# A change to a kernel

A Trainium2 kernel in raw Bass. Each change is traced through the code before it is run; then its result is given, and at the end why.

## The inputs

From the reference program:

~~~python
kernel_name = 'mk_vit_tower_d1_tok_img2048_r4_cd74d9'
~~~

The reference program's inputs, by name, type and shape:

~~~text
x: float32 [16, 256, 64, 2]
L0_tok_log_dt: float32 [256]
L0_tok_B_ri: float32 [256, 64, 2]
L0_tok_inv_A_real: float32 [256, 64]
L0_tok_A_imag: float32 [256, 64]
L0_attn_w_qkv: float32 [512, 1536]
L0_attn_b_qkv: float32 [1536]
L0_attn_pool_q: float32 [4, 512]
L0_attn_w_lm_qkv: float32 [512, 1536]
L0_attn_b_lm_qkv: float32 [1536]
L0_attn_w_lm_out: float32 [512, 512]
L0_attn_b_lm_out: float32 [512]
L0_attn_w_l2t_q: float32 [512, 512]
L0_attn_b_l2t_q: float32 [512]
L0_attn_w_l2t_out: float32 [512, 512]
L0_attn_b_l2t_out: float32 [512]
L0_attn_w_lm_kv: float32 [512, 1024]
L0_attn_b_lm_kv: float32 [1024]
L0_attn_w_out: float32 [512, 512]
L0_attn_b_out: float32 [512]
L0_attn_w_gate: float32 [512, 32]
L0_attn_b_gate: float32 [32]
L0_ffn_w_gate: float32 [2048, 512]
L0_ffn_w_up: float32 [2048, 512]
L0_ffn_w_down: float32 [512, 2048]
~~~

## The kernel

This version passes the check below. Parts that the changes do not touch are left out, as marked.

~~~python
import math
from contextlib import ExitStack, contextmanager
import concourse.bass as bass
import numpy as np
from concourse import mybir
ALU = mybir.AluOpType
ACT = mybir.ActivationFunctionType
AX = mybir.AxisListType
F32 = mybir.dt.float32
BF16 = mybir.dt.bfloat16
FP8 = mybir.dt.float8e4
U32 = mybir.dt.uint32
P = 128
BATCH = 16
TOK = 256
D = 512
NST = 64
H = 32
DH = 16
M = 4
S = 64
# ... lines 22 to 24 left out
I = 2048
KC = D // P
# ... lines 27 to 42 left out
def shape_constants():
# ... lines 44 to 49 left out
    rc = np.repeat(cos, 2, axis=1)
    rs = np.stack([-sin, sin], axis=-1).reshape(TOK, DH)
# ... lines 52 to 69 left out
    def __init__(self, eng, sem, per=0, turn=None):
        self.eng, self.sem, self.per, self.turn, self.n = eng, sem, per, turn, 0
# ... lines 72 to 81 left out
class PerTile:
    def __init__(self, sem, per=1):
        self.sem, self.per = sem, per
    def credit(self, eng):
        eng.sem_inc(self.sem, 2 * self.per)
    def upto(self, t, j=None):
        return t * self.per + (2 * self.per + (self.per if j is None else j))
    def done(self, t, back):
        return t * self.per + (3 - back) * self.per
def tokenizer(nc, A, consts_d, h_d):
# ... lines 92 to 94 left out
    with ctx:
        def sb(name, shape, dt=F32):
            return ctx.enter_context(nc.sbuf_tensor(name, shape, dt))
# ... lines 98 to 118 left out
        ps = [ctx.enter_context(nc.psum_tensor(f"tk_ps{i}", [P, 512], F32)) for i in range(8)]
# ... lines 120 to 122 left out
        def c(name):
            a, b = CAT[name]
            return cst[:, a:b]
        ident = c("ident")
# ... lines 127 to 152 left out
        def _(sp):
            sp.dma_start(cst[:], consts_d).then_inc(s_ld, 16)
            sp.dma_start(ldt[:], A["L0_tok_log_dt"].rearrange("(a p) -> p a", p=P)).then_inc(s_ld, 16)
            sp.dma_start(iar[:], A["L0_tok_inv_A_real"].rearrange("(a p) n -> p a n", p=P)).then_inc(s_ld, 16)
            sp.dma_start(aim[:], A["L0_tok_A_imag"].rearrange("(a p) n -> p a n", p=P)).then_inc(s_ld, 16)
            sp.dma_start(bri[:], A["L0_tok_B_ri"].rearrange("(a p) n r -> p a n r", p=P)).then_inc(s_ld, 16)
# ... lines 159 to 173 left out
        def _(act):
# ... lines 175 to 181 left out
            for k in range(2):
                act.wait_ge(s_tr, k + 1)
                act.activation(par[:, :, k * P:(k + 1) * P], ps[k][:].rearrange("p (q t) -> p q t", q=4),
                               ACT.Copy).then_inc(s_ev, 1)
            for k in range(16):
                ri, q, a = k // 8, (k % 8) // 2, k % 2
                act.wait_ge(s_tr, k + 3)
                act.activation(X[:, ri, 4 * q:4 * q + 4, a * P:(a + 1) * P],
                               ps[(k + 2) % 8][:].rearrange("p (q t) -> p q t", q=4), ACT.Copy).then_inc(s_ev, 1)
# ... lines 191 to 195 left out
            for w in range(2):
                act.wait_ge(s_wph, 2 + w)
                act.activation(W[:, w], W[:, w], ACT.Sin, scale=-TWO_PI, bias=tau[:, 1 + w:2 + w]).then_inc(s_wsn, 1)
# ... lines 199 to 388 left out
class PoolAttention:
    def __init__(self, nc, ctx, name):
        def sb(n, shape, dt=F32):
            return ctx.enter_context(nc.sbuf_tensor(f"{name}_{n}", shape, dt))
        def count(n, per=1):
            return PerTile(nc.alloc_semaphore(f"{name}_{n}"), per)
# ... lines 395 to 431 left out
    def tensor_transpose(self, pe, t, bank, ident):
        pe.wait_ge(self.prob.sem, self.prob.upto(t))
        pe.transpose(bank[:, P:2 * P], self.pa[:].rearrange("p b s -> p (b s)"), ident).then_inc(self.ptp.sem, 1)
# ... lines 435 to 440 left out
    def tensor_sums(self, pe, t, bank, v):
        pe.wait_ge(self.ptc.sem, self.ptc.upto(t))
        for c in range(KC):
            ins = pe.matmul(bank[:, c * 64:(c + 1) * 64], v[:, c * P:(c + 1) * P],
                            self.pT[:, :, 32 * c:32 * c + 32], start=True, stop=True)
        ins.then_inc(self.sums.sem, 1)
    def vector_pick(self, dve, t, bank, headm, out):
        dve.wait_ge(self.sums.sem, self.sums.upto(t))
        dve.wait_ge(self.lm.sem, self.lm.done(t, 1))
        dve.tensor_tensor(self.lmx[:].rearrange("p c b h m -> p (c b) h m"),
                          bank[:, 0:256].rearrange("p (c h m) -> p c h m", c=8, h=8),
                          headm[:, None, :, None].to_broadcast([P, 8, 8, M]), ALU.mult).then_inc(self.read.sem, 1)
        dve.wait_ge(self.read.sem, self.read.upto(t))
        for b in range(2):
            ins = dve.tensor_reduce(out(b), self.lmx[:, :, b].rearrange("p c h m -> p c m h"), AX.X, ALU.add)
        ins.then_inc(self.lm.sem, 1)
def attention_local(nc, A, K, h_s, q_s, k_s, v_s, o_s):
    ctx = ExitStack()
    with ctx:
        def sb(name, shape, dt=F32):
            return ctx.enter_context(nc.sbuf_tensor("al_" + name, shape, dt))
        def sem(name):
            return nc.alloc_semaphore("al_" + name)
        def count(name, per=1):
# ... lines 465 to 472 stand in the diff
        pq = sb("pq", [P, KC, M])
        pqs = sb("pqs", [P, KC, 8, M])
        kpar = sb("kpar", [P, 2])
        caus = sb("caus", [P, 8, S], BF16)
        hx = sb("hx", [P, 2, D])
        bn = sb("bn", [P, 2, 6])
        mv = sb("mv", [P, 2, 2])
        ve = sb("ve", [P, 2])
        y1 = sb("y1", [P, 2])
# ... lines 482 to 488 stand in the diff
        tg = sb("tg", [P, H])
        omg = sb("omg", [P, 2, H])
        v = sb("v", [P, 2, D])
        vbd = sb("vbd", [P, 2, 2, 4, KC, 2, DH + 1])
        qT = sb("qT", [P, 2, KC, P])
        kT = sb("kT", [P, 2, KC, P])
        kbd = sb("kbd", [P, KC, 2, 2, S])
        p = sb("p", [P, 4, 512])
        pT = sb("pT", [P, 4, 512])
        b_row, b_tmp = (x[0:1].rearrange("p g n -> p (g n)")[:, 0:3 * D + H] for x in (pT, p))
        mx = sb("mx", [P, H])
        rden = sb("rden", [P, H])
        rg = sb("rg", [P, H])
        o = sb("o", [P, 2, D + H])
        qwt, qv, qe, qq = (sb(n, [P, 3, D]) for n in ("qwt", "qv", "qe", "qq"))
        qeb, qinv, qback = sb("qeb", [P, 48], U32), sb("qinv", [P, 48]), sb("qback", [P, 48])
        ps = ctx.enter_context(nc.psum_tensor("al_ps", [P, 8, 512], F32))
        s_w = sem("s_w")
        s_wl = sem("s_wl")
        s_b3 = sem("s_b3")
# ... lines 509 to 516 stand in the diff
        sub_r = count("sub", 4)
        exp_r = count("exp", 4)
        pt_p = count("ptp", 4)
        pt_a = count("pta", 2)
        pt_d = count("ptd", 2)
        v_out, qk_out, o_out = ([count(f"{n}_out{T}", per) for T in range(2)] for n, per in (
            ("v", 16), ("qk", 32), ("o", 16)))
# ... lines 524 to 526 left out
        wq_in, wx_r, wv_r, we_r = count("wq_in", 48), count("wx"), count("wv"), count("we")
        wq_r, wt_p, wt_r = count("wq", 3), count("wtp", 3), count("wtr", 3)
        s_pw, s_pset_w = sem("s_pw"), sem("s_pset_w")
        att = PoolAttention(nc, ctx, "ap")
        def weight_sources(n):
            wg_, wu_, wd_ = A["L0_ffn_w_gate"], A["L0_ffn_w_up"], A["L0_ffn_w_down"]
            m = n % BATCH
            return (wg_[bass.ds(m * P, P), :], wu_[bass.ds(m * P, P), :],
                    wd_[bass.ds((m % 4) * P, P), bass.ds((m // 4) * D, D)])
        def weight_targets(n):
            return (K.wgT[:, :, bass.ds(n * P, P)], K.wuT[:, :, bass.ds(n * P, P)],
# ... lines 538 to 556 stand in the diff
            def weights(n):
                sp.wait_ge(wv_r.sem, wv_r.done(n, 1))
                for u, x in enumerate(weight_sources(n)):
                    sp.dma_start(qwt[:, u], x).then_inc(wq_in.sem, 16)
            weights(0)
# ... lines 562 to 601 stand in the diff
                    ins = pool.tensor_tensor(blocks(qv[:, u]), blocks(qwt[:, u]), spread(qinv[:, 16 * u:16 * u + 16]),
                                             ALU.mult)
                ins.then_inc(wv_r.sem, 1)
            def rounded(n, ls):
                pool.wait_ge(we_r.sem, we_r.upto(n))
                for u in range(3):
                    ls(pool.tensor_tensor(qv[:, u], qv[:, u], qe[:, u], ALU.add))
                    ls(pool.tensor_tensor(qv[:, u], qv[:, u], qe[:, u], ALU.subtract))
                    pool.wait_ge(wt_p.sem, wt_p.upto(n - 1, u + 1))
                    pool.tensor_tensor(blocks(qq[:, u]), blocks(qv[:, u]), spread(qback[:, 16 * u:16 * u + 16]),
# ... lines 612 to 663 stand in the diff
                    att.scalar_copy(act, t, ps[:, 7])
# ... lines 665 to 675 stand in the diff
            dve.memset(ones3[:], 1.0).then_inc(s_set, 1)
            dve.wait_ge(s_pset, 1)
            for T in range(2):
# ... lines 679 to 685 stand in the diff
            st(dve.tensor_tensor(pqs[:], pq[:, :, None, :].to_broadcast([P, KC, 8, M]),
# ... lines 687 to 698 stand in the diff
                ls.mark(dve.bn_aggr(mv[:, 0], bn[:, 0]))
# ... lines 700 to 724 stand in the diff
                block_exponents(dve, ls, qwt[:].rearrange("p u (k s) -> p (u k) s", s=QB), qeb[:], qinv[:], qback[:],
                                2, -2)
                ls.wait(ls.n)
                dve.sem_inc(wx_r.sem, 1)
            def binades(n, ls):
                dve.wait_ge(wv_r.sem, wv_r.upto(n))
                ls(dve.tensor_scalar(qe[:].bitcast(U32), qv[:].bitcast(U32), EXP_MASK, None, ALU.bitwise_and))
                ls.mark(dve.tensor_scalar(qe[:], qe[:], 1.0, ROUND / 2, ALU.max, ALU.mult))
                ls(dve.tensor_scalar(qv[:], qv[:], 6.0, -6.0, ALU.min, ALU.max))
# ... lines 734 to 742 stand in the diff
                for T in range(2):
                    t = i * 2 + T
                    dve.wait_ge(kT_r.sem, kT_r.upto(t))
                    dve.wait_ge(s_p.sem, s_p.done(t, 1))
                    for r in range(2):
                        ins = dve.tensor_scalar(kbd[:, :, :, r].rearrange("p c b s -> p (c b) s"),
# ... lines 749 to 754 stand in the diff
                    dve.wait_ge(pt_p.sem, pt_p.done(t, 1))
                    for g in range(4):
                        dve.tensor_tensor(p[:, g].rearrange("p (h s) -> p h s", s=S),
                                          ps[:, g].rearrange("p (h s) -> p h s", s=S),
# ... lines 759 to 770 stand in the diff
                    att.vector_pick(dve, t, ps[:, 7, 256:], c("headm"), lambda b: K.lmfT[
                        :, :, bass.ds(i * NL + (2 * T + b) * M, M)])
                    dve.wait_ge(pv_p.sem, pv_p.upto(t))
                    pv = ps[:, 0:2, 0:272].rearrange("p b (k r d) -> p b k r d", k=8, r=2)
                    for b in range(2):
                        ls.mark(dve.reciprocal(rden[:, 16 * b:16 * b + 16].rearrange("p (k r) -> p k r", r=2),
                                               pv[:, b, :, :, DH]))
# ... lines 778 to 781 left out
                    for g in range(4):
                        k0 = 4 * (g % 2)
                        ins = dve.tensor_tensor(
                            o[:, T, 0:D].rearrange("p (c g r d) -> p g c r d", c=KC, g=4, r=2)[:, g],
                            pv[:, g // 2, k0:k0 + 4, :, 0:DH],
                            rg[:, 8 * g:8 * g + 8].rearrange("p (c r) -> p c r", r=2)[:, :, :, None]
                            .to_broadcast([P, KC, 2, DH]), ALU.mult)
                    ins.then_inc(o_r.sem, 1)
# ... lines 790 to 847 stand in the diff
                            for g in range(4):
                                rows = slice(32 * g, 32 * g + 32)
                                ins = pe.matmul(ps[b * S:(b + 1) * S, g, k * P:(k + 1) * P],
                                                qT[rows, T, k, b * S:(b + 1) * S],
# ... lines 852 to 858 stand in the diff
                        for k in range(KC):
# ... lines 860 to 865 stand in the diff
                            pe.wait_ge(pt_d.sem, pt_d.upto(t, 1))
                        elif g == 2:
                            pe.wait_ge(pt_a.sem, pt_a.upto(t, 2))
                        elif g == 3:
                            pe.wait_ge(pt_d.sem, pt_d.upto(t, 2))
                        for k in range(KC):
                            for b in range(2):
                                kk = 4 * (g % 2) + k
                                ins = pe.matmul(ps[b * S:(b + 1) * S, g // 2, 34 * kk:34 * kk + 34],
                                                pT[:, g, k * P + b * S:k * P + (b + 1) * S],
# ... lines 876 to 886 stand in the diff
        def sb(name, shape, dt=F32):
            return ctx.enter_context(nc.sbuf_tensor("la_" + name, shape, dt))
# ... lines 889 to 891 left out
        ident = c("ident")
# ... lines 893 to 899 left out
        v = sb("v", [P, 2, H, DH + 1])
# ... lines 901 to 906 left out
        ps = ctx.enter_context(nc.psum_tensor("la_ps", [P, 8, 512], F32))
        s_w, s_w2 = sem("w_in"), sem("w2_in")
        s_set, s_qk_p, s_qk, s_kbd, s_v_p, s_v = (sem(n) for n in ("set", "qkp", "qkc", "kbdc", "vp", "vc"))
        s_s, s_mx, s_sub, s_exp, s_pt, s_pta, s_ptd, s_pv, s_rd, s_lo = (sem(n) for n in (
            "s", "mxc", "sub", "exp", "pt", "pta", "ptd", "pv", "rd", "loc"))
        s_lot, s_lotc, s_op, s_lm, s_qp, s_q = (sem(n) for n in ("lot", "lotc", "op", "lm", "qp", "qc"))
        block = ctx.enter_context(nc.Block())
        @block.sync
        def _(sp):
            sp.dma_start(w[:], A["L0_attn_w_lm_qkv"].rearrange("(c p) n -> p c n", p=P)).then_inc(s_w, 16)
            sp.dma_start(bqk[:], A["L0_attn_b_lm_qkv"][0:2 * D].rearrange("(c p) -> p c", p=P)).then_inc(s_w, 16)
            sp.dma_start(bv[:], A["L0_attn_b_lm_qkv"][2 * D:].partition_broadcast(P)).then_inc(s_w, 16)
            sp.dma_start(wo[:], A["L0_attn_w_lm_out"].rearrange("(c p) n -> p c n", p=P)).then_inc(s_w2, 16)
            sp.dma_start(bo[:], A["L0_attn_b_lm_out"].rearrange("(c p) -> p c", p=P)).then_inc(s_w2, 16)
            sp.dma_start(wq[:], A["L0_attn_w_l2t_q"].rearrange("(c p) n -> p c n", p=P)).then_inc(s_w2, 16)
            sp.dma_start(bq[:], A["L0_attn_b_l2t_q"].rearrange("(c p) -> p c", p=P)).then_inc(s_w2, 16)
        @block.scalar
        def _(act):
            act.wait_ge(s_w, 48)
            for m in range(2 * KC):
                act.wait_ge(s_qk_p, m + 1)
                act.activation(qkT[:, m], ps[:, m, 0:ROWS], ACT.Identity, bias=bqk[:, m:m + 1]).then_inc(s_qk, 1)
            for n in range(4):
# ... lines 930 to 932 left out
                for g in (0, 2):
                    act.wait_ge(s_pt, 4 * n + g + 1)
                    act.activation(pT[:, n % 2, g], ps[:, 4 * (n % 2) + g], ACT.Copy).then_inc(s_pta, 1)
# ... lines 936 to 940 left out
        def _(dve):
            dve.tensor_scalar(kpar[:], c("par"), SCALE, None, ALU.mult).then_inc(s_set, 1)
            dve.tensor_copy(mask[:], c("lmask")[:, None, :].to_broadcast([P, 4, P])).then_inc(s_set, 1)
            dve.memset(v[:, :, :, DH:DH + 1], 1.0).then_inc(s_set, 1)
# ... lines 945 to 951 left out
            dve.wait_ge(s_w, 48)
            for R in range(2):
                dve.wait_ge(s_v_p, R + 1)
                dve.tensor_tensor(v[:, R, :, 0:DH], ps[:, R].rearrange("p (h d) -> p h d", d=DH),
                                  bv[:].rearrange("p (h d) -> p h d", d=DH), ALU.add).then_inc(s_v, 1)
            for n in range(4):
# ... lines 958 to 973 left out
                dve.reciprocal(rd, pv[:, :, :, :, DH]).then_inc(s_rd, 1)
# ... lines 975 to 981 left out
            for m in range(KC):
                dve.wait_ge(s_op, m + 1)
                dve.scalar_tensor_tensor(K.lmfT[:, m], ps[:, 4 + m, 0:ROWS], bo[:, m:m + 1], K.lmfT[:, m],
                                         ALU.add, ALU.add).then_inc(s_lm, 1)
            for m in range(KC):
                dve.wait_ge(s_qp, m + 1)
                dve.tensor_scalar(K.l2qT[:, :, m], ps[:, m, 0:ROWS].rearrange("p (i r) -> p i r", r=NL), bq[:, m:m + 1],
                                  SCALE, ALU.add, ALU.mult).then_inc(s_q, 1)
        @block.tensor
        def _(pe):
            pe.wait_ge(s_w, 48)
# ... lines 993 to 1058 left out
def landmarks_from_tokens(nc, K, k_s, v_s):
    ctx = ExitStack()
    with ctx:
        def sb(name, shape, dt=F32):
            return ctx.enter_context(nc.sbuf_tensor("lt_" + name, shape, dt))
# ... lines 1064 to 1067 left out
        kT, v = sb("kT", [P, 2, 2, KC, P]), sb("v", [P, 2, 2, D])
# ... lines 1069 to 1073 left out
        ps = ctx.enter_context(nc.psum_tensor("lt_ps", [P, 6, 512], F32))
# ... lines 1075 to 1082 left out
        def _(sp):
            for i in range(BATCH):
# ... lines 1085 to 1087 left out
                sp.dma_start(kT[:, u].rearrange("p t c d -> p t (c d)"),
                             k_s[2 * i:2 * i + 2].rearrange("a p d -> p a d")).then_inc(s_k[u], 16)
# ... lines 1090 to 1096 left out
        def _(act):
            act.wait_ge(s_zero, 1)
            def exp(i):
# ... lines 1100 to 1103 left out
                for y in range(Y):
                    ins = act.activation(pa[:, u, y], scores_b(u)[:, y * S:(y + 1) * S], ACT.Exp,
                                         bias=nmax[:, u, y:y + 1], accum_out=tot[:, u, y:y + 1])
# ... lines 1107 to 1123 left out
        def _(dve):
# ... lines 1125 to 1138 left out
            def norm(i):
                u = i % 2
                dve.wait_ge(s_exp, i + 1)
                dve.reciprocal(tot[:, u], tot[:, u]).then_inc(s_rec, 1)
                dve.wait_ge(s_rec, i + 1)
                dve.tensor_tensor(pa[:, u], pa[:, u], tot[:, u, :, None].to_broadcast([P, Y, S]), ALU.mult
                                  ).then_inc(s_norm, 1)
# ... lines 1146 to 1212 left out
def landmark_keys(nc, A, K, gv_s):
    ctx = ExitStack()
    with ctx:
        def sb(name, shape, dt=F32):
            return ctx.enter_context(nc.sbuf_tensor("lk_" + name, shape, dt))
# ... lines 1218 to 1222 left out
        ps = ctx.enter_context(nc.psum_tensor("lk_ps", [P, 8, 512], F32))
        s_w, s_op, s_lm, s_kp, s_vp, s_v, s_out = (sem(n) for n in ("w", "op", "lm", "kp", "vp", "v", "out"))
        block = ctx.enter_context(nc.Block())
        @block.sync
        def _(sp):
            sp.dma_start(wo[:], A["L0_attn_w_l2t_out"].rearrange("(c p) n -> p c n", p=P)).then_inc(s_w, 16)
            sp.dma_start(wkv[:], A["L0_attn_w_lm_kv"].rearrange("(c p) n -> p c n", p=P)).then_inc(s_w, 16)
            sp.dma_start(bo[:], A["L0_attn_b_l2t_out"].rearrange("(c p) -> p c", p=P)).then_inc(s_w, 16)
# ... lines 1231 to 1271 left out
    st(eng.tensor_reduce(ebits.bitcast(F32), x, AX.X, ALU.max, apply_absolute_value=True))
# ... lines 1273 to 1277 left out
def rsqrt_steps(dve, st, var, ve, y, t, pair=False):
# ... lines 1279 to 1289 left out
def attention_global(nc, A, K, h_s, q_s, o_s, gv_s, h1_s):
    ctx = ExitStack()
    with ctx:
        def sb(name, shape, dt=F32):
            return ctx.enter_context(nc.sbuf_tensor("ag_" + name, shape, dt))
        def sem(name):
            return nc.alloc_semaphore("ag_" + name)
        def count(name, per=1):
            return PerTile(sem(name), per)
        c = K.c
        ident = c("ident")
        w = sb("w", [P, KC, D])
        b_row, b_tmp = sb("b_row", [1, D]), sb("b_tmp", [1, D])
        b_parts, b3, ones3 = sb("b_parts", [1, 3, D], BF16), sb("b3", [3, D], BF16), sb("ones3", [3, P], BF16)
# ... lines 1304 to 1313 left out
        ve, y, t1, nmr = (sb(n, [P, 2]) for n in ("ve", "y", "t1", "nmr"))
        xn, xv = sb("xn", [P, 2, D]), sb("xv", [P, 2, D])
# ... lines 1316 to 1318 left out
        ps = ctx.enter_context(nc.psum_tensor("ag_ps", [P, 7, 512], F32))
        psx = ctx.enter_context(nc.psum_tensor("ag_psx", [P, 8, P], BF16))
        s_w, s_wl, s_b3, s_set, s_d = (sem(n) for n in ("w_in", "wl", "b3s", "set", "d"))
# ... lines 1322 to 1325 left out
        s_p, sub_r, exp_r, sg_r, pt_p, pt_r, pv_p, a2_r, a_r, at_p, at_r = (count(n) for n in (
            "s", "sub", "exp", "sgr", "ptp", "ptr", "pv", "a2_r", "a_r", "atp", "atr"))
        h1_r, ex_r, xv_r, xq_r, xt_p, xt_r = (count(n) for n in ("h1r", "exr", "xvr", "xqr", "xtp", "xtr"))
# ... lines 1329 to 1336 left out
        def _(sp):
# ... lines 1338 to 1348 left out
            def gates(i):
                both(gate[:], o_s, g_in, i, slice(D, D + H))
# ... lines 1351 to 1355 left out
            def values(i):
                for r in range(8):
                    sp.dma_start(gvr[r * NL:(r + 1) * NL], gv_s[bass.ds(element(i) * NL, NL)]
                                 ).then_inc(gv_in.sem, 16)
# ... lines 1360 to 1400 left out
        def _(pool):
# ... lines 1402 to 1410 left out
            def values(i):
                pool.wait_ge(pv_p.sem, pv_p.done(i, 1))
                pool.wait_ge(gv_in.sem, gv_in.upto(i))
                pool.tensor_tensor(gvbd[:], gvr[:].rearrange("p (c h d) -> p c h d", c=KC, h=8),
                                   c("headm")[:, None, :, None].to_broadcast([P, KC, 8, DH]), ALU.mult
                                   ).then_inc(gbd_r.sem, 1)
# ... lines 1417 to 1621 left out
def ffn(nc, K, h1_s, out):
    ctx = ExitStack()
    with ctx:
        def sb(name, shape, dt=F32):
            return ctx.enter_context(nc.sbuf_tensor("ff_" + name, shape, dt))
        def count(name, per=1):
            return PerTile(nc.alloc_semaphore("ff_" + name), per)
# ... lines 1629 to 1644 left out
        s_d = nc.alloc_semaphore("ff_d")
# ... lines 1646 to 1736 left out
        def _(pe):
            for q in (g_p, up_p, zt_p, dn_p):
                q.credit(pe)
            def project(bank, wT, done, t, hf):
                for n in range(2):
                    for k in range(KC):
                        ins = pe.matmul(bank[:, n], K.xqT[:, k, bass.ds(t * P, P)],
                                        wT[:, k, (2 * hf + n) * D:(2 * hf + n + 1) * D],
                                        start=(k == 0), stop=(k == KC - 1))
                ins.then_inc(done.sem, 1)
            def gates(q, t, hf):
                pe.wait_ge(sg_r.sem, sg_r.done(q, 1))
                project(gate, K.wgT, g_p, t, hf)
# ... lines 1750 to 1796 left out
    def c(self, name):
        a, b = CAT[name]
        return self.cst[:, a:b]
def load_constants(nc, K, consts_d):
    with nc.semaphore("kc_in") as s_in, nc.semaphore("kc_set") as s_set, nc.Block() as block:
# ... lines 1802 to 1808 left out
            dve.tensor_copy(K.identb[:], K.c("ident")).then_inc(s_set, 1)
@contextmanager
def phase(nc):
    before = nc.snapshot_sems()
# ... lines 1813 to 1815 left out
def build(nc, A, consts_d, out):
    def scratch(name, shape, dt=F32):
        return nc.dram_tensor(name, shape, dt, kind="Internal").ap()
    NT = 2 * BATCH
    h_s = scratch("h_s", (BATCH, TOK, D))
    q_s, k_s, v_s = (scratch(n, (NT, P, D)) for n in ("q_s", "k_s", "v_s"))
# ... lines 1822 to 1870 left out
~~~

## The check

Each version is built for the chip and then run in the instruction-level simulator with its race detector on. The run must end, and the outputs must be finite and agree with the reference within bounds. A version can fail by a data race, a semaphore race, a deadlock, NaN or inf, wrong values, a read of memory that it has not written, or a refusal by the build. The simulator fills memory that was never written with NaN and refuses most reads of bytes that still belong to an earlier tile.

## Change 1, to the kernel above

~~~diff
--- before.py
+++ after.py
@@ -465,8 +465,9 @@
             return PerTile(sem(name), per)
         c = K.c
         ident = c("ident")
-        w = sb("w", [P, KC, 3 * D])
-        wg = sb("wg", [P, KC, H])
+        w = sb("w", [P, KC, 3 * D + H])
+        half = D // 2
+        gate0 = 2 * D + half
         b_parts = sb("b_parts", [1, 3, 3 * D + H], BF16)
         b3 = sb("b3", [3, 3 * D + H], BF16)
         ones3 = sb("ones3", [3, P], BF16)
@@ -482,7 +483,7 @@
         y2 = sb("y2", [P, 2])
         nmr = sb("nmr", [P, 2])
         xn = sb("xn", [P, 2, D])
-        xT = sb("xT", [P, KC, P])
+        xT = sb("xT", [P, 2, KC, P])
         r1 = sb("r1", [P, 2 * H, DH])
         r2 = sb("r2", [P, 2 * H, DH])
         qk = sb("qk", [P, 2 * D])
@@ -509,8 +510,9 @@
         s_set = sem("s_set")
         s_pset = sem("s_pset")
         hx_in = [count(f"hx_in{u}", 16) for u in range(2)]
-        xn_r, xt_p, xT_r, gate_p, qkv_p, rope_r, qk_r, v_r, tg_r = (count(n) for n in (
-            "xnc", "xtp", "xTc", "gatep", "qkvp", "rope", "qkc", "vc", "tgc"))
+        xn_r, xt_p, xT_r, vg_a, vg_b, vs_r, v_r, tg_r = (count(n) for n in (
+            "xnc", "xtp", "xTc", "vga", "vgb", "vsc", "vc", "tgc"))
+        k_p, q_p, kr_r, qr_r, ks_r, qs_r = (count(n) for n in ("kp", "qp", "ropek", "ropeq", "ksum", "qsum"))
         qT_p, qT_r, kT_p, kT_r, kbd_r, pv_p, o_r = (count(n) for n in (
             "qTp", "qTc", "kTp", "kTc", "kbdc", "pvp", "oc"))
         s_p = count("sp", 4)
@@ -538,19 +540,27 @@
                     K.wdT[:, bass.ds((n // 4) * KC, KC), bass.ds((n % 4) * P, P)])
         blocks = lambda x: x.rearrange("p (k s) -> p k s", s=QB)
         spread = lambda x: x[:, :, None].to_broadcast([P, 16, QB])
-        pvx = ps[:, 6].rearrange("p (c g r d) -> p g c r d", c=KC, g=4, r=2)
         block = ctx.enter_context(nc.Block())
         @block.sync
         def _(sp):
-            sp.dma_start(w[:], A["L0_attn_w_qkv"].rearrange("(c p) n -> p c n", p=P)).then_inc(s_w, 16)
-            sp.dma_start(wg[:], A["L0_attn_w_gate"].rearrange("(c p) n -> p c n", p=P)).then_inc(s_w, 16)
-            sp.dma_start(b_row[:, 0:3 * D], A["L0_attn_b_qkv"].rearrange("(a n) -> a n", a=1)).then_inc(s_wl, 16)
-            sp.dma_start(b_row[:, 3 * D:], A["L0_attn_b_gate"].rearrange("(a n) -> a n", a=1)).then_inc(s_wl, 16)
+            wv = A["L0_attn_w_qkv"].rearrange("(c p) n -> p c n", p=P)
+            sp.dma_start(w[:, :, 0:gate0], wv[:, :, 0:gate0]).then_inc(s_w, 16)
+            sp.dma_start(w[:, :, gate0 + H:], wv[:, :, gate0:]).then_inc(s_w, 16)
+            sp.dma_start(w[:, :, gate0:gate0 + H], A["L0_attn_w_gate"].rearrange("(c p) n -> p c n", p=P)
+                         ).then_inc(s_w, 16)
+            bias = A["L0_attn_b_qkv"].rearrange("(a n) -> a n", a=1)
+            sp.dma_start(b_row[:, 0:gate0], bias[:, 0:gate0]).then_inc(s_wl, 16)
+            sp.dma_start(b_row[:, gate0 + H:], bias[:, gate0:]).then_inc(s_wl, 16)
+            sp.dma_start(b_row[:, gate0:gate0 + H], A["L0_attn_b_gate"].rearrange("(a n) -> a n", a=1)
+                         ).then_inc(s_wl, 16)
             for cc in range(KC):
                 sp.dma_start(pq[:, cc], A["L0_attn_pool_q"][:, cc * P:(cc + 1) * P].rearrange("m p -> p m")
                              ).then_inc(s_wl, 16)
             for q in (*hx_in, *v_out, *qk_out, *o_out):
                 q.credit(sp)
+            def tokens(n, T):
+                sp.dma_start(hx[:, T], h_s[bass.ds(n % BATCH, 1), T * P:(T + 1) * P].rearrange("a p d -> (a p) d")
+                             ).then_inc(hx_in[T].sem, 16)
             for T in range(2):
                 sp.dma_start(hx[:, T], h_s[0, T * P:(T + 1) * P]).then_inc(hx_in[T].sem, 16)
             wq_in.credit(sp)
@@ -562,40 +572,45 @@
             sp.wait_ge(s_b3, 1)
             for k in range(3):
                 sp.dma_start(b3[k:k + 1], b_parts[0:1, k]).then_inc(s_w, 16)
+            for n in (1, 2):
+                for T in range(2):
+                    sp.wait_ge(xn_r.sem, xn_r.upto((n - 1) * 2 + T))
+                    sp.dma_start(hx[:, T], h_s[n, T * P:(T + 1) * P]).then_inc(hx_in[T].sem, 16)
             weights(1)
             with sp.Fori(0, BATCH) as i:
-                for T in range(2):
-                    sp.wait_ge(xn_r.sem, xn_r.upto(i * 2 + T))
-                    sp.dma_start(hx[:, T], h_s[bass.ds((i + 1) % BATCH, 1), T * P:(T + 1) * P].rearrange(
-                        "a p d -> (a p) d")).then_inc(hx_in[T].sem, 16)
                 for T in range(2):
                     t = i * 2 + T
                     row = lambda x: x[bass.ds(t, 1)].rearrange("a p d -> (a p) d")
                     sp.wait_ge(v_r.sem, v_r.upto(t))
                     sp.dma_start(row(v_s), v[:, T]).then_inc(v_out[T].sem, 16)
+                    sp.wait_ge(kT_r.sem, kT_r.upto(t))
+                    sp.dma_start(row(k_s), kT[:, T].rearrange("p c t -> p (c t)")).then_inc(qk_out[T].sem, 16)
                     sp.wait_ge(qT_r.sem, qT_r.upto(t))
                     sp.dma_start(row(q_s), qT[:, T].rearrange("p c t -> p (c t)")).then_inc(qk_out[T].sem, 16)
-                    sp.wait_ge(kT_r.sem, kT_r.upto(t))
-                    sp.dma_start(row(k_s), kT[:, T].rearrange("p c t -> p (c t)")).then_inc(qk_out[T].sem, 16)
+                    if T == 1:
+                        weights(i + 2)
+                    sp.wait_ge(xn_r.sem, xn_r.upto(t + 4))
+                    tokens(i + 3, T)
                     sp.wait_ge(o_r.sem, o_r.upto(t))
                     sp.dma_start(row(o_s), o[:, T]).then_inc(o_out[T].sem, 16)
-                    if T == 0:
-                        weights(i + 2)
             for q in (*v_out, *qk_out, *o_out):
                 sp.wait_ge(q.sem, q.upto(BATCH - 1))
             for q in hx_in:
-                sp.wait_ge(q.sem, q.upto(BATCH))
+                sp.wait_ge(q.sem, q.upto(BATCH + 2))
             sp.wait_ge(wq_in.sem, wq_in.upto(BATCH + 1))
         @block.gpsimd
         def _(pool):
             pool.memset(vbd[:], 0.0).then_inc(s_pset, 1)
             pool.memset(att.pT[:], 0.0).then_inc(att.zeroed, 1)
-            qk_r.credit(pool)
-            def rope_sum(t):
-                pool.wait_ge(rope_r.sem, rope_r.upto(t))
-                pool.wait_ge(kT_p.sem, kT_p.done(t, 1))
-                pool.tensor_tensor(qk[:].rearrange("p (h d) -> p h d", d=DH), r1[:], r2[:], ALU.add
-                                   ).then_inc(qk_r.sem, 1)
+            ks_r.credit(pool)
+            qs_r.credit(pool)
+            def rope_sums(t):
+                for part, ready, free, out in ((1, kr_r, kT_p, ks_r), (0, qr_r, qT_p, qs_r)):
+                    pool.wait_ge(ready.sem, ready.upto(t))
+                    pool.wait_ge(free.sem, free.done(t, 1))
+                    heads = slice(part * H, (part + 1) * H)
+                    pool.tensor_tensor(qk[:, part * D:(part + 1) * D].rearrange("p (h d) -> p h d", d=DH), r1[:, heads],
+                                       r2[:, heads], ALU.add).then_inc(out.sem, 1)
             def scaled(n):
                 pool.wait_ge(wx_r.sem, wx_r.upto(n))
                 for u in range(3):
@@ -612,52 +627,66 @@
                                        ALU.mult).then_inc(wq_r.sem, 1)
             wv_r.credit(pool)
             wq_r.credit(pool)
-            rope_sum(0)
             scaled(0)
             rounded(0, Steps(pool, s_pset_w, 6))
+            rope_sums(0)
             with pool.Fori(0, BATCH) as i:
                 for T in range(2):
-                    rope_sum(i * 2 + T + 1)
-                    if T == 0:
+                    if T == 1:
                         scaled(i + 1)
-                    else:
+                    rope_sums(i * 2 + T + 1)
+                    if T == 1:
                         ls = Steps(pool, s_pw, 6, i)
                         rounded(i + 1, ls)
                         ls.end()
         @block.scalar
         def _(act):
-            for q in (xT_r, v_r, tg_r, qT_r, kT_r, exp_r, pt_a, wt_r):
+            for q in (xT_r, vs_r, v_r, tg_r, qT_r, kT_r, exp_r, pt_a, wt_r):
                 q.credit(act)
             att.credits(None, act, None)
             act.wait_ge(s_pset, 1)
             act.wait_ge(att.zeroed, 1)
-            def x_and_gate(t):
+            def turned(t, T):
                 act.wait_ge(xt_p.sem, xt_p.upto(t))
-                act.activation(xT[:].rearrange("p c t -> p (c t)"), ps[:, 6], ACT.Copy).then_inc(xT_r.sem, 1)
-                act.wait_ge(gate_p.sem, gate_p.upto(t))
-                act.wait_ge(rope_r.sem, rope_r.done(t, 1))
-                act.activation(tg[:], ps[:, 6, 0:H], ACT.Tanh, scale=0.5).then_inc(tg_r.sem, 1)
+                act.activation(xT[:, T].rearrange("p c t -> p (c t)"), ps[:, 6], ACT.Copy).then_inc(xT_r.sem, 1)
             def values(t, i, T):
-                act.wait_ge(qkv_p.sem, qkv_p.upto(t))
+                act.wait_ge(vg_a.sem, vg_a.upto(t))
                 act.wait_ge(v_out[T].sem, v_out[T].done(i, 1))
-                act.activation(v[:, T], ps[:, 6], ACT.Copy)
+                act.activation(v[:, T, 0:half], ps[:, 2, 0:half], ACT.Copy)
+                act.wait_ge(qr_r.sem, qr_r.done(t, 1))
+                act.activation(tg[:], ps[:, 2, half:half + H], ACT.Tanh, scale=0.5).then_inc(tg_r.sem, 1)
+                act.wait_ge(vg_b.sem, vg_b.upto(t))
+                act.activation(v[:, T, half:], ps[:, 3, 0:half], ACT.Copy).then_inc(vs_r.sem, 1)
+            def paired_values(t, T):
+                act.wait_ge(vs_r.sem, vs_r.upto(t))
+                vx = v[:, T].rearrange("p (c g r d) -> p g c r d", c=KC, g=4, r=2)
                 for b in range(2):
                     for r in range(2):
                         ins = act.activation(vbd[r * S:(r + 1) * S, T, b, :, :, r, 0:DH],
-                                             pvx[b * S:(b + 1) * S, :, :, r], ACT.Copy)
+                                             vx[b * S:(b + 1) * S, :, :, r], ACT.Copy)
                 ins.then_inc(v_r.sem, 1)
-            x_and_gate(0)
+            def weights_out(i, u, bank):
+                act.wait_ge(wt_p.sem, wt_p.upto(i, u + 1))
+                act.activation(weight_targets(i)[u], ps[:, bank].rearrange("p (k r) -> p k r", k=KC), ACT.Copy
+                               ).then_inc(wt_r.sem, 1)
+            turned(0, 0)
+            turned(1, 1)
             values(0, 0, 0)
+            paired_values(0, 0)
             with act.Fori(0, BATCH) as i:
                 for T in range(2):
                     t = i * 2 + T
+                    act.wait_ge(kT_p.sem, kT_p.upto(t))
+                    act.wait_ge(qk_out[T].sem, qk_out[T].done(i, 1))
+                    act.activation(kT[:, T].rearrange("p c t -> p (c t)"), ps[:, 5], ACT.Copy).then_inc(kT_r.sem, 1)
                     act.wait_ge(qT_p.sem, qT_p.upto(t))
-                    act.wait_ge(qk_out[T].sem, qk_out[T].done(i, 1))
                     act.activation(qT[:, T].rearrange("p c t -> p (c t)"), ps[:, 4], ACT.Copy).then_inc(qT_r.sem, 1)
-                    act.wait_ge(kT_p.sem, kT_p.upto(t))
-                    act.activation(kT[:, T].rearrange("p c t -> p (c t)"), ps[:, 5], ACT.Copy).then_inc(kT_r.sem, 1)
+                    values(t + 1, i + T, 1 - T)
+                    if T == 1:
+                        weights_out(i, 1, 4)
                     att.scalar_exp(act, t, ps[:, 7])
-                    x_and_gate(t + 1)
+                    paired_values(t + 1, 1 - T)
+                    turned(t + 2, T)
                     for g in range(4):
                         act.wait_ge(sub_r.sem, sub_r.upto(t, g + 1))
                         act.activation(p[:, g], p[:, g], ACT.Exp).then_inc(exp_r.sem, 1)
@@ -665,11 +694,7 @@
                     for g in (0, 2):
                         act.wait_ge(pt_p.sem, pt_p.upto(t, g + 1))
                         act.activation(pT[:, g], ps[:, g], ACT.Copy).then_inc(pt_a.sem, 1)
-                    values(t + 1, i + T, 1 - T)
-                    for u, out in list(enumerate(weight_targets(i)))[2 * T:2 * T + 2]:
-                        act.wait_ge(wt_p.sem, wt_p.upto(i, u + 1))
-                        act.activation(out, ps[:, 2 + u % 2].rearrange("p (k r) -> p k r", k=KC), ACT.Copy
-                                       ).then_inc(wt_r.sem, 1)
+                    weights_out(i, 2 * T, 6)
         @block.vector
         def _(dve):
             st = Steps(dve, s_dset)
@@ -679,7 +704,7 @@
                 dve.memset(vbd[0:S, T, :, :, :, 0, DH:DH + 1], 1.0)
                 ins = dve.memset(vbd[S:P, T, :, :, :, 1, DH:DH + 1], 1.0)
             ins.then_inc(s_set, 1)
-            dve.wait_ge(s_wl, 16 * 6)
+            dve.wait_ge(s_wl, 16 * 7)
             three_parts(nc, dve, st, b_row, b_parts, b_tmp)
             st.mark(dve.tensor_copy(caus[:], c("causal")[:, None, :].to_broadcast([P, 8, S])))
             st.mark(dve.tensor_scalar(kpar[:], c("par"), SCALE, None, ALU.mult))
@@ -687,12 +712,12 @@
                                  c("headm")[:, None, :, None].to_broadcast([P, KC, 8, M]), ALU.mult))
             st(dve.tensor_scalar(pqs[:], pqs[:], SCALE, None, ALU.mult))
             dve.sem_inc(s_b3, 1)
-            for q in (xn_r, rope_r, kbd_r, sub_r, pt_d, o_r):
+            for q in (xn_r, kr_r, qr_r, kbd_r, sub_r, pt_d, o_r):
                 q.credit(dve)
             att.credits(None, None, dve)
-            def norm(i, ls):
-                for T in range(2):
-                    dve.wait_ge(hx_in[T].sem, hx_in[T].upto(i))
+            def statistics(n, ls):
+                for T in range(2):
+                    dve.wait_ge(hx_in[T].sem, hx_in[T].upto(n))
                     ls.mark(dve.bn_stats(bn[:, T], hx[:, T]))
                 ls.wait(ls.n)
                 dve.sem_inc(s_tick, 1)
@@ -700,25 +725,28 @@
                 ls(dve.bn_aggr(mv[:, 1], bn[:, 1]))
                 rsqrt_steps(dve, ls, mv[:, :, 1], ve[:], y1[:], y2[:], pair=True)
                 ls(dve.scalar_tensor_tensor(nmr[:], mv[:, :, 0], -1.0, y1[:], ALU.mult, ALU.mult))
-                for T in range(2):
-                    dve.wait_ge(xt_p.sem, xt_p.done(i * 2 + T, 2))
-                    dve.tensor_scalar(xn[:, T], hx[:, T], y1[:, T:T + 1], nmr[:, T:T + 1], ALU.mult, ALU.add
-                                      ).then_inc(xn_r.sem, 1)
-            def rope(t, i, T):
+            def normalised(t, T):
+                dve.wait_ge(xt_p.sem, xt_p.done(t, 2))
+                dve.tensor_scalar(xn[:, T], hx[:, T], y1[:, T:T + 1], nmr[:, T:T + 1], ALU.mult, ALU.add
+                                  ).then_inc(xn_r.sem, 1)
+            def rope(t, T, part):
+                proj, ready, free = ((q_p, qr_r, qs_r), (k_p, kr_r, ks_r))[part]
+                dve.wait_ge(proj.sem, proj.upto(t))
+                dve.wait_ge(free.sem, free.done(t, 1))
+                x = ps[:, 4 + part].rearrange("p (h d) -> p h d", d=DH)
+                rc = c("rope_c")[:, T * DH:(T + 1) * DH]
+                rs = c("rope_s")[:, T * DH:(T + 1) * DH]
+                heads = slice(part * H, (part + 1) * H)
+                dve.tensor_tensor(r1[:, heads], x, rc[:, None, :].to_broadcast([P, H, DH]), ALU.mult)
+                for e in range(2):
+                    ins = dve.tensor_tensor(r2[:, heads, e::2], x[:, :, 1 - e::2],
+                                            rs[:, None, e::2].to_broadcast([P, H, DH // 2]), ALU.mult)
+                ins.then_inc(ready.sem, 1)
+            def gates(t, i, T):
                 dve.wait_ge(tg_r.sem, tg_r.upto(t))
                 dve.wait_ge(o_out[T].sem, o_out[T].done(i, 1))
                 dve.tensor_scalar(omg[:, T], tg[:], -0.5, 0.5, ALU.mult, ALU.add)
                 dve.tensor_scalar(o[:, T, D:], tg[:], 0.5, 0.5, ALU.mult, ALU.add)
-                dve.wait_ge(qkv_p.sem, qkv_p.upto(t))
-                dve.wait_ge(qk_r.sem, qk_r.done(t, 1))
-                x = ps[:, 4:6].rearrange("p b (h d) -> p (b h) d", d=DH)
-                rc = c("rope_c")[:, T * DH:(T + 1) * DH]
-                rs = c("rope_s")[:, T * DH:(T + 1) * DH]
-                dve.tensor_tensor(r1[:], x, rc[:, None, :].to_broadcast([P, 2 * H, DH]), ALU.mult)
-                for e in range(2):
-                    ins = dve.tensor_tensor(r2[:, :, e::2], x[:, :, 1 - e::2],
-                                            rs[:, None, e::2].to_broadcast([P, 2 * H, DH // 2]), ALU.mult)
-                ins.then_inc(rope_r.sem, 1)
             def exponents(n, ls):
                 dve.wait_ge(wq_in.sem, wq_in.upto(n))
                 dve.wait_ge(wq_r.sem, wq_r.done(n, 1))
@@ -734,9 +762,15 @@
                 dve.sem_inc(we_r.sem, 1)
             wx_r.credit(dve)
             we_r.credit(dve)
-            norm(0, st)
+            for n in range(2):
+                statistics(n, st)
+                for T in range(2):
+                    normalised(n * 2 + T, T)
+                dve.wait_ge(xn_r.sem, xn_r.upto(n * 2 + 1))
+            exponents(0, st)
+            gates(0, 0, 0)
+            rope(0, 0, 1)
             rope(0, 0, 0)
-            exponents(0, st)
             binades(0, st)
             with dve.Fori(0, BATCH) as i:
                 ls = Steps(dve, s_d, 38, i)
@@ -749,6 +783,10 @@
                                                 kT[:, T].rearrange("p c (b s) -> p (c b) s", s=S),
                                                 kpar[:, r:r + 1], None, ALU.mult)
                     ins.then_inc(kbd_r.sem, 1)
+                    if T == 0:
+                        statistics(i + 2, ls)
+                    else:
+                        exponents(i + 1, ls)
                     att.vector_max(dve, t, ps[:, 7])
                     dve.wait_ge(s_p.sem, s_p.upto(t))
                     ls(dve.tensor_reduce(mx[:], ps[:, 0:4].rearrange("p b (h s) -> p (b h) s", s=S), AX.X, ALU.max))
@@ -759,12 +797,12 @@
                                           mx[:, 8 * g:8 * g + 8, None].to_broadcast([P, 8, S]), ALU.subtract
                                           ).then_inc(sub_r.sem, 1)
                     att.vector_norm(dve, t, ls)
-                    if T == 0:
-                        norm(i + 1, ls)
-                        exponents(i + 1, ls)
-                    else:
+                    rope(t + 1, 1 - T, 1)
+                    if T == 1:
                         binades(i + 1, ls)
-                    rope(t + 1, i + T, 1 - T)
+                    normalised(t + 4, T)
+                    gates(t + 1, i + T, 1 - T)
+                    rope(t + 1, 1 - T, 0)
                     for g in (1, 3):
                         dve.wait_ge(pt_p.sem, pt_p.upto(t, g + 1))
                         dve.tensor_copy(pT[:, g], ps[:, g]).then_inc(pt_d.sem, 1)
@@ -790,58 +828,65 @@
                 ls.end()
         @block.tensor
         def _(pe):
-            for q in (xt_p, gate_p, qkv_p, qT_p, kT_p, s_p, pt_p, pv_p, wt_p):
+            for q in (xt_p, vg_a, vg_b, k_p, q_p, qT_p, kT_p, s_p, pt_p, pv_p, wt_p):
                 q.credit(pe)
             att.credits(pe, None, None)
-            pe.wait_ge(s_w, 16 * 5)
+            pe.wait_ge(s_w, 16 * 6)
             pe.wait_ge(s_set, 2)
             pe.wait_ge(s_dset, 9)
-            def project(t, T):
+            def turn(t, T):
                 pe.wait_ge(xn_r.sem, xn_r.upto(t))
-                pe.wait_ge(v_r.sem, v_r.done(t, 1))
                 for k in range(KC):
                     ins = pe.transpose(ps[:, 6, k * P:(k + 1) * P], xn[:, T, k * P:(k + 1) * P], ident)
                 ins.then_inc(xt_p.sem, 1)
+            def project(out, T, cols):
+                pe.matmul(out, ones3[:], b3[:, cols], start=True, stop=False)
+                for k in range(KC):
+                    ins = pe.matmul(out, xT[:, T, k], w[:, k, cols], start=False, stop=(k == KC - 1))
+                return ins
+            def values(t, T):
                 pe.wait_ge(xT_r.sem, xT_r.upto(t))
-                for out, n, rhs, first in ((ps[:, 6, 0:H], 3, wg, None), (ps[:, 4], 0, w, qT_r), (ps[:, 5], 1, w, kT_r),
-                                           (ps[:, 6], 2, w, tg_r)):
-                    if n < 2:
-                        pe.wait_ge(first.sem, first.done(t, 1))
-                    elif n == 2:
-                        pe.wait_ge(first.sem, first.upto(t))
-                    cols = slice(n * D, n * D + (D if n < 3 else H))
-                    pe.matmul(out, ones3[:], b3[:, cols], start=True, stop=False)
+                pe.wait_ge(vs_r.sem, vs_r.done(t, 1))
+                project(ps[:, 2, 0:half + H], T, slice(2 * D, gate0 + H)).then_inc(vg_a.sem, 1)
+                project(ps[:, 3, 0:half], T, slice(gate0 + H, 3 * D + H)).then_inc(vg_b.sem, 1)
+            def weights(i, u, bank):
+                pe.wait_ge(wq_r.sem, wq_r.upto(i, u + 1))
+                for k in range(KC):
+                    ins = pe.transpose(ps[:, bank, k * P:(k + 1) * P], qq[:, u, k * P:(k + 1) * P], ident)
+                ins.then_inc(wt_p.sem, 1)
+            turn(0, 0)
+            pe.wait_ge(xT_r.sem, xT_r.upto(0))
+            turn(1, 1)
+            values(0, 0)
+            project(ps[:, 5], 0, slice(D, 2 * D)).then_inc(k_p.sem, 1)
+            project(ps[:, 4], 0, slice(0, D)).then_inc(q_p.sem, 1)
+            with pe.Fori(0, BATCH) as i:
+                for T in range(2):
+                    t = i * 2 + T
+                    pe.wait_ge(ks_r.sem, ks_r.upto(t))
                     for k in range(KC):
-                        ins = pe.matmul(out, xT[:, k], rhs[:, k, cols] if n < 3 else rhs[:, k], start=False,
-                                        stop=(k == KC - 1))
-                    if n == 3:
-                        ins.then_inc(gate_p.sem, 1)
-                ins.then_inc(qkv_p.sem, 1)
-            project(0, 0)
-            with pe.Fori(0, BATCH) as i:
-                for T in range(2):
-                    t = i * 2 + T
-                    pe.wait_ge(qk_r.sem, qk_r.upto(t))
+                        ins = pe.transpose(ps[:, 5, k * P:(k + 1) * P], qk[:, D + k * P:D + (k + 1) * P], ident)
+                    ins.then_inc(kT_p.sem, 1)
+                    pe.wait_ge(qs_r.sem, qs_r.upto(t))
                     for k in range(KC):
                         ins = pe.transpose(ps[:, 4, k * P:(k + 1) * P], qk[:, k * P:(k + 1) * P], ident)
                     ins.then_inc(qT_p.sem, 1)
-                    for k in range(KC):
-                        ins = pe.transpose(ps[:, 5, k * P:(k + 1) * P], qk[:, D + k * P:D + (k + 1) * P], ident)
-                    ins.then_inc(kT_p.sem, 1)
+                    values(t + 1, 1 - T)
                     pe.wait_ge(kT_r.sem, kT_r.upto(t))
                     pe.wait_ge(att.read.sem, att.read.done(t, 1))
                     for k in range(KC):
                         ins = pe.matmul(ps[32 * k:32 * k + 32, 7, 0:P], pqs[:, k].rearrange("p h m -> p (h m)"),
                                         kT[:, T, k], start=True, stop=True)
                     ins.then_inc(att.scores.sem, 1)
-                    pe.wait_ge(pt_a.sem, pt_a.done(t, 1))
-                    pe.wait_ge(pt_d.sem, pt_d.done(t, 1))
+                    pe.wait_ge(qT_r.sem, qT_r.upto(t))
+                    if T == 1:
+                        weights(i, 1, 4)
                     pe.wait_ge(o_r.sem, o_r.done(t, 1))
-                    pe.wait_ge(wt_r.sem, wt_r.upto(i, 2) if T else wt_r.done(i, 1))
                     for g in range(4):
+                        if g == 2:
+                            pe.wait_ge(vs_r.sem, vs_r.upto(t + 1))
                         pe.matmul(ps[:, g], K.identb[:], caus[:].rearrange("p h s -> p (h s)"),
                                   start=True, stop=False, skip_group_check=True)
-                    pe.wait_ge(qT_r.sem, qT_r.upto(t))
                     pe.wait_ge(kbd_r.sem, kbd_r.upto(t))
                     for k in range(KC):
                         for b in range(2):
@@ -852,7 +897,12 @@
                                                 kbd[rows, k, b].rearrange("p r s -> p (r s)"),
                                                 start=False, stop=True, skip_group_check=True)
                     ins.then_inc(s_p.sem, 4)
-                    project(t + 1, 1 - T)
+                    pe.wait_ge(wt_r.sem, wt_r.upto(i, 1) if T else wt_r.done(i, 1))
+                    turn(t + 2, T)
+                    project(ps[:, 5], 1 - T, slice(D, 2 * D)).then_inc(k_p.sem, 1)
+                    if T == 1:
+                        pe.wait_ge(wt_r.sem, wt_r.upto(i, 2))
+                    project(ps[:, 4], 1 - T, slice(0, D)).then_inc(q_p.sem, 1)
                     att.tensor_transpose(pe, t, ps[:, 7], ident)
                     for g in range(4):
                         pe.wait_ge(exp_r.sem, exp_r.upto(t, g + 1))
@@ -860,6 +910,9 @@
                             ins = pe.transpose(ps[:, g, k * P:(k + 1) * P], p[:, g, k * P:(k + 1) * P], ident)
                         ins.then_inc(pt_p.sem, 1)
                     att.tensor_sums(pe, t, ps[:, 7, 256:], v[:, T])
+                    pe.wait_ge(xT_r.sem, xT_r.upto(t + 2))
+                    weights(i, 2 * T, 6)
+                    pe.wait_ge(v_r.sem, v_r.upto(t))
                     for g in range(4):
                         if g == 0:
                             pe.wait_ge(pt_a.sem, pt_a.upto(t, 1))
@@ -876,11 +929,6 @@
                                                 vbd[:, T, b, g, k].rearrange("p r d -> p (r d)"),
                                                 start=True, stop=True)
                     ins.then_inc(pv_p.sem, 1)
-                    for u in (range(2) if T == 0 else range(2, 3)):
-                        pe.wait_ge(wq_r.sem, wq_r.upto(i, u + 1))
-                        for k in range(KC):
-                            ins = pe.transpose(ps[:, 2 + u % 2, k * P:(k + 1) * P], qq[:, u, k * P:(k + 1) * P], ident)
-                        ins.then_inc(wt_p.sem, 1)
 def landmark_attention(nc, A, K, L):
     ctx = ExitStack()
     with ctx:
~~~

### Trace

1. Inventory of the hunks.
- Allocation: `w` becomes [P,KC,1568] and `wg` goes; `half`=256, `gate0`=1280; `xT` gets two slots.
- Counters: `vg_a, vg_b, vs_r, k_p, q_p, kr_r, qr_r, ks_r, qs_r` replace `gate_p, qkv_p, rope_r, qk_r`; `pvx` goes.
- SP: split weight and bias loads, prologue tokens 1 and 2, `tokens(i+3,T)`, reordered stores, `weights(i+2)` at T=1.
- Pool: `rope_sums` in halves, `scaled` at T=1.
- ACT: `turned`, `values` from banks 2/3, `paired_values` from SBUF `v`, `weights_out`.
- DVE: `s_wl` 112, `statistics`/`normalised`, halved `rope`, `gates`, new order.
- PE: `s_w` 96, `turn`, `project`, `values`, `weights`, new order; waits on `pt_a.done`, `pt_d.done` and one on `v_r` removed or moved.

2. Counter rule. Credit gives 2·per. `upto(t)` is (t+3)·per, so tile t is done. `done(t,1)` is (t+2)·per, so tile t-1 is done; `done(t,2)` means tile t-2. Each new counter is credited and incremented by one engine: PE for `vg_a, vg_b, k_p, q_p`; ACT for `vs_r`; DVE for `kr_r, qr_r`; Pool for `ks_r, qs_r`. No counter lacks its credit.

3. Do columns and load counts agree? `w` holds 0:1280 qkv, 1280:1312 gate, 1312:1568 the remaining 256 of v. `b_row` has the same split, and its width is 3D+H. PE's `slice(2*D, gate0+H)` is 288 wide into `ps[:,2,0:288]`; `slice(gate0+H, 3*D+H)` is 256 into bank 3. Both fit one bank. `s_w` gets 3 loads plus 3 `b3` rows, 96. `s_wl` gets 3+4, 112. Both waits ask for the full sum.

4. Prologue, could it lock? DVE normalises tiles 0 and 1 on credits. SP then loads n=1 at `xn_r.upto(0)` and `upto(1)`. `normalised(2,0)` waits `xt_p`≥3, which is `turn(0,0)`; that needs `s_w` 96, whose `b3` rows SP issued earlier. `normalised(3,1)` needs `turn(1,1)`, which needs ACT's `turned(0,0)`. SP loads n=2 after `xn_r.upto(2)` and `upto(3)`, then `weights(1)` waits for `scaled(0)`, fed by `exponents(0, st)`. Pool's `rounded(0)` asks `wt_p`≥4..6, all credited, and `binades(0)`, which DVE reaches because both ropes ask only 2 of `ks_r`/`qs_r`. ACT's `values(0,0,0)` asks `qr_r`≥2, credited. The start drains.

5. Could `y1`/`nmr` be overwritten while the first `normalised` pair reads them? The prologue has `dve.wait_ge(xn_r.sem, xn_r.upto(n * 2 + 1))`. In the loop, `statistics(i+2)` sets them at T=0 and `normalised(t+4,T)` uses them at T=0 and 1, n=i+2 in both. Before the next `statistics`, DVE waits for `pt_p`, `pv_p` and its own later steps. The Steps quota of 38 stays: one statistics, one exponents, one binades per trip.

6. Tokens. `hx[:,T]` for n=i+3 is loaded after `xn_r.upto(t+4)`, the last reader of n=i+2. Trip i=0 reads n=2, from the prologue; middle trip i=7 reads n=9, loaded in trip 6. The last load is n=18, and `hx_in.upto(18)` matches 19 loads. Each slot has one load in flight, since DVE saw the previous one land.

7. Banks 2 and 3: does `values(t+1)` overwrite p transposes of tile t-1? The removed `pt_a.done`/`pt_d.done` waits raise the question. PE's own previous trip waited `pt_a.upto(t-1,2)` and `pt_d.upto(t-1,2)` before pv, so banks 2 and 3 were drained. Then score writes to bank 2 wait `vs_r.upto(t+1)` at g==2. ACT reads bank 2 after `vg_a` while PE is in bank 3, a separate bank. Banks 0 and 1 are covered by `o_r.done(t,1)`.

8. Banks 4, 5, 6. Bank 5: rope reads it, `kr_r`, `ks_r`, transposes, ACT copies, `kT_r.upto(t)`, next projection. Bank 4 is the same through `qT_r.upto(t)`; at T=1 `weights(i,1,4)` fills it, and `wt_r.upto(i,2)` precedes `project(ps[:,4])`. Bank 6: `turn(t+2)` waits `wt_r.done(i,1)` at T=0 (u=2 of i-1) or `upto(i,1)` at T=1 (u=0 of i); `weights(i,2*T,6)` waits `xT_r.upto(t+2)`. The u order is 0,1,2 on PE and on ACT alike.

9. Slot reuse in SBUF. `xT[:,T]` is rewritten for t+2 after `turn(t+2)`, which PE issues after all projections of tile t; the Trainium skill (TensorE page) states that MATMULs complete in program order. `v[:,1-T]` for t+1 is written after `vg_a`, itself after `tensor_sums(t-1)` and pv of t-1; the store is covered by `v_out`. `tensor_sums(t)` reads `v[:,T]` with no wait of its own: `vs_r.done(t+1,1)` in `values(t+1)` already demanded tile t. `vbd` has `v_r.upto(t)` before pv.

10. `tg` has one slot. ACT's tanh for t+1 waits `qr_r.done(t+1,1)`, tile t's q rope, which DVE issues after `gates(t)`. In the prologue `gates(0,0,0)` also precedes that rope. `gates(t+1)` writes `omg[:,1-T]`, not the slot tile t reads. `o[:,1-T,D:]` waits `o_out[1-T].done(i+T,1)`, a store SP issued one tile earlier.

11. `paired_values` operands: SBUF to SBUF, 64 partitions starting at 0 or 64, shapes [64,4,4,16] on each side, RAW covered by `vs_r.upto`. ACT reads SBUF legally. The partition move existed with a PSUM source; starts are quadrant aligned.

12. Cycle search, trip i at T=1. Pool: `scaled(i+1)` needs `exponents(i+1)`, which needs `kT_r.upto(2i+1)` (from the T=0 sums), `wq_in.upto(i+1)` (issued a trip earlier) and `wq_r` of i. Pool's `rounded(i)` needed u=0..2 of i-1 on PE, at the end of trip i-1. SP's `weights(i+2)` waits for that same `scaled(i+1)`, and nothing before it needs SP's later tokens. ACT's `weights_out(i,1,4)` waits on PE's `weights(i,1,4)`, behind `qT_r.upto(t)`, already given. DVE's k rope waits `k_p`, behind `turn(t+2)`, whose `xn_r` is two tiles old. `normalised(t+4)` waits exactly that turn. No edge returns.

13. Last trip, i=15: turns reach 33, normalised reaches 35 and asks tile 33 turned; `scaled(16)`, `weights(17)` and `wq_in.upto(17)` agree. Space grows only 2 KiB per partition for `xT`, the old `w`+`wg` equalling the new `w`. The visible phase buffers sum to about 137 KiB; the K buffers are left out, so the total cannot be formed.

14. Weighing. No fault was met. The riskiest new access is `values(t+1)` into banks 2 and 3 ahead of the scores, closed by `pt_a.upto`/`pt_d.upto` before and `vs_r.upto(t + 1)` after. Residual risk lies in the left-out Steps body and the single-slot `tg`. The forecast is a pass.

Verdict before the run: it passes the check (chance of passing: 86 in 100).

### Result

The version passed the check. It also gave the right result on a Trainium2 chip.

## Why change 1 passed

A near version failed with a data race:

~~~text
PsumBankConflict: PSUM bank conflict (core 0): PE WRITE(al_ps) and the earlier Activation READ(al_ps) both use PSUM bank 3, partitions 0-31, and nothing orders them: the earlier instruction is Activation instruction #102 and engine PE is only synchronized with Activation instructions through #101.
Prior Instruction I-1028 : ACT Activation wait:S[al_vgb]>=3 out=[dt.float32@al_v_set+256:[[1024, 128], [1, 256]]] in=[dt.float32@al_ps_set+1536:[[4096, 128], [1, 256]], 0, 1, 0] func=ActivationFunctionType.Copy  update:S[al_vsc]++1
[cut]
~~~

From that version to this one:

~~~diff
--- before.py
+++ after.py
@@ -847,4 +847,5 @@
             def values(t, T):
                 pe.wait_ge(xT_r.sem, xT_r.upto(t))
+                pe.wait_ge(vs_r.sem, vs_r.done(t, 1))
                 project(ps[:, 2, 0:half + H], T, slice(2 * D, gate0 + H)).then_inc(vg_a.sem, 1)
                 project(ps[:, 3, 0:half], T, slice(gate0 + H, 3 * D + H)).then_inc(vg_b.sem, 1)
~~~

The most fragile place is the first trip. The prologue's `values(0, 0)` fills banks 2 and 3, and the loop's `values(t + 1, 1 - T)` soon fills them again for tile 1. Before that, PE waits for `qs_r.upto(0)`. The q rope behind it follows `gates(0, 0, 0)`, which waits on `tg_r`, so PE is ordered only as far as ACT's tanh. ACT's next instruction, the copy of bank 3 into `v[:, T, half:]`, is not covered.

`pe.wait_ge(vs_r.sem, vs_r.done(t, 1))` covers it: for t=1 it asks 3, that is two credits plus tile 0's copy.

The near version lacks that line. Its message names a bank 3 read with `wait:S[al_vgb]>=3`, output `al_v_set+256` and update `S[al_vsc]++1`, which is exactly tile 0's copy. PE is "only synchronized" through #101, likely the tanh. The message does not name the PE write; it is likely tile 1's bank 3 projection.

In later trips the g == 2 wait `vs_r.upto(t + 1)` already orders the preceding tile's copy. The deciding rule, two engines on one PSUM bank and quadrant must be ordered, is stated by the message and by the Trainium skill's PSUM page. The passing version also ran correctly on a chip.

The trace in hindsight. The forecast was right. Step 9 carried the deciding line, noting that `vs_r.done(t+1,1)` "already demanded tile t", but used it for SBUF `v`, not for bank 3.

Step 7 is false for t=0: "PE's own previous trip waited" has no previous trip, and the prologue contains no `pt_a` or `pt_d` wait. Step 14 repeats this in "closed by `pt_a.upto`/`pt_d.upto` before"; for tile 1 the closing line is `vs_r.done(1, 1)` = 3. Step 13's "about 137 KiB" is about 133 KiB from the printed shapes, `att` excluded.

The pass settles step 14's doubts about the left-out Steps body and the single-slot `tg` for this check.

To carry over. When a PSUM bank is filled in a prologue and again in the loop, trace the first refill separately: waits from a previous trip do not exist yet, and a chain through one reader's semaphore does not cover the same engine's next read.
